# A change to a kernel

A Trainium2 kernel in raw Bass. Each change is traced through the code before it is run; then its result is given, and at the end why.

## The inputs

From the reference program:

~~~python
kernel_name = 'mk_decoder_postln_d1_seqx_r8_ff77a2'
~~~

The reference program's inputs, by name, type and shape:

~~~text
x: float32 [128, 64, 128]
ctx_1024: float32 [128, 64, 128]
L0_attn_W_in: float32 [384, 128]
L0_attn_W_out: float32 [128, 128]
L0_attn_ln_g: float32 [128]
L0_attn_ln_b: float32 [128]
L0_xattn_ln1_g: float32 [128]
L0_xattn_ln1_b: float32 [128]
L0_xattn_ln2_g: float32 [128]
L0_xattn_ln2_b: float32 [128]
L0_xattn_Wq: float32 [128, 1024]
L0_xattn_Wkv: float32 [128, 2048]
L0_xattn_Wo: float32 [1024, 128]
L0_ffn_W1: float32 [8, 128, 512]
L0_ffn_b1: float32 [8, 512]
L0_ffn_W2: float32 [8, 512, 128]
L0_ffn_b2: float32 [8, 128]
L0_ffn_Wg: float32 [128, 8]
L0_ffn_bg: float32 [8]
~~~

## The kernel

This version passes the check below. Parts that the changes do not touch are left out, as marked.

~~~python
import concourse.bass as bass
from concourse import mybir
from contextlib import ExitStack
FFN_ROWS = 256
def ffn_tiles(tokens, experts):
    return (2 * tokens + experts * (FFN_ROWS - 1)) // FFN_ROWS
def decoder_layer(nc, x, ctx_in, w_in, w_out, ln_g, ln_b, ln1_g, ln1_b, ln2_g, ln2_b,
                  w_q, w_kv, w_o, expert_w, w_g, b_g, rot_cos, rot_sin, batch_of, eye,
                  before, expert_ids, region_base, row_ids, tile_ids, x_rows, y_rows, out):
    F32 = mybir.dt.float32
    BF16 = mybir.dt.bfloat16
    I32 = mybir.dt.int32
# ... lines 13 to 16 left out
    B, S, D = x.shape
    P = 128
# ... lines 19 to 26 left out
    ROT = D // 2
# ... lines 28 to 38 left out
    NF = ffn_tiles(N, E)
    ROW = D + 2
    RING, W_RING, X_SLOTS = 4, 8, 8
    ZT = 4
    NZ = NT // ZT
    QS_SCALE = 1.0 / HD ** 0.5
    x_t = x.rearrange("(t b) s d -> t (b s) d", b=BT)
    ctx_t = ctx_in.rearrange("(t b) s d -> t (b s) d", b=BT)
    out_z = out.rearrange("(t b) s d -> t (b s) d", b=BT)
    ctx = ExitStack()
    with ctx:
        def sb(name, shape, dt=F32):
            return ctx.enter_context(nc.sbuf_tensor(name, shape, dt))
        def pb(name):
            return ctx.enter_context(nc.psum_tensor(name, [P, 512], F32))
        def sem(name):
            return ctx.enter_context(nc.semaphore(name))
        ident = sb("ident", [P, P])
        cosb = sb("cosb", [P, ROT])
        sinb = sb("sinb", [P, ROT])
        member = sb("member", [P, BT])
        m_half = sb("m_half", [P, ZT])
        gcol = sb("gcol", [P, 1])
        bcol = sb("bcol", [P, 1])
        g_ctx = sb("g_ctx", [P, 1])
# ... lines 64 to 70 stand in the diff
        value_w = sb("value_w", [P, H, D])
        win_raw = sb("win_raw", [P, 3, D])
        wout_raw = sb("wout_raw", [P, D])
        wq_raw = sb("wq_raw", [P, H * HD])
        wkv_raw = sb("wkv_raw", [P, 2 * H * HD])
        wo_raw = sb("wo_raw", [P, H // 2, D])
        wqT = sb("wqT", [P, H // 2, D])
        wkT = sb("wkT", [P, H // 2, D])
        wvT = sb("wvT", [P, H // 2, D])
        X_RING = 4
        x_raw = sb("x_raw", [P, X_RING, D])
        c_raw = sb("c_raw", [P, X_RING, D])
        st_in = sb("st_in", [P, 2, 2, 6])
        mv_in = sb("mv_in", [P, 2, 2, 2])
        ve_in = sb("ve_in", [P, 2, 2])
# ... lines 86 to 92 stand in the diff
        se_qk = sb("se_qk", [P, 2, 2])
        rs_qk = sb("rs_qk", [P, 2, 2])
        turned = sb("turned", [P, 2, 2, ROT])
        kv_prod = sb("kv_prod", [P, 2, D])
        k_pick = sb("k_pick", [P, 2, BT])
        yT = sb("yT", [P, 2, P])
        z1 = sb("z1", [P, 2, D])
        st_z1 = sb("st_z1", [P, 2, 6])
        mv_z1 = sb("mv_z1", [P, 2, 2])
        ve_z1 = sb("ve_z1", [P, 2, 2])
        rs_z1 = sb("rs_z1", [P, 2, 2])
        l_hat = sb("l_hat", [P, 2, D])
        KV_RING = 4
        kv_hi = sb("kv_hi", [P, KV_RING, BT, D], F32R)
        kv_lo = sb("kv_lo", [P, KV_RING, BT, D], F32R)
        kvT = sb("kvT", [P, 4, 4, S])
        lT_hi = sb("lT_hi", [P, 2, 2, P], F32R)
        lT_lo = sb("lT_lo", [P, 2, 2, P], F32R)
        u_sb = sb("u_sb", [P, 2, 2 * BT, H, S])
        tT = sb("tT", [P, 2, H, P])
        z2 = sb("z2", [P, 2, D])
        st_z2 = sb("st_z2", [P, 2, 6])
        mv_z2 = sb("mv_z2", [P, 2, 2])
        ve_z2 = sb("ve_z2", [P, 2, 1])
        rs_z2 = sb("rs_z2", [P, 2, 1])
# ... lines 118 to 205 left out
        def A_QKV(j):
            return chain_bank(j)[:, 0:3 * D]
        def A_XT(j):
            return chain_bank(j)[:, 384:512]
# ... lines 210 to 217 left out
        B_GATE = ps_b[:, 144:144 + E]
        KV_BACK = ps_b[:, 256:512]
        F_XT = [ps_o[:, 0:T], ps_a[:, 0:T]]
        F_H = [ps_s, [ps_pT, ps_b]]
        F_Y = [ps_t[:, 0:TB * D], ps_u[:, 0:TB * D]]
        def KVT(j):
            return (ps_pT if 2 <= j < 4 else ps_u)[:, 0:BT * P]
        def U_BANK(n):
            return ps_t if n < 8 and n % 2 else ps_u
        s_norm = sem("s_norm")
        s_rot = sem("s_rot")
        s_lat = sem("s_lat")
        s_gate = sem("s_gate")
        s_place = sem("s_place")
        s_ident = sem("s_ident")
        s_win = sem("s_win")
        s_wq = sem("s_wq")
        s_wk = sem("s_wk")
        s_wv = sem("s_wv")
        s_wo = sem("s_wo")
        half_set = sem("half_set")
        win_kept = sem("win_kept")
        prep_ps = sem("prep_ps")
        prep_act = sem("prep_act")
# ... lines 242 to 249 stand in the diff
        x2T_ps x2T_done gate_ps logits_done gexp_done top_done top_at_done den_i_done
# ... lines 251 to 258 stand in the diff
         x2_done, x2T_ps, x2T_done, gate_ps, logits_done, gexp_done,
         top_done, top_at_done, den_i_done, weight_done, atf_done, picked_done, mask_done, seen_done, rows_kept,
         rids_kept, rank_ps, pos_all_done, pos_sel_done, pos_f_done, pos_done, pad_ready, cnt_ps, tab,
         tab_ready, f_xT_ps, f_x_upper_done, f_xT_done, f_w_upper_done, f_w1_hi_done, f_w1_lo_done, f_h_ps, f_h_done, f_y_ps, f_yb_done, f_id_done, f_y_done, e_sum_done, e_z_done, e_stats,
         e_moments, e_eps, e_rstd, e_nm_done, e_out_done) = [sem(n) for n in names]
        s_out = [sem("s_out0"), sem("s_out1")]
        x_routed = [sem("x_routed0"), sem("x_routed1")]
        PAD_RING = 4
        pad_filled = [sem(f"pad_filled{q}") for q in range(PAD_RING)]
        dump_filled = sem("dump_filled")
        f_in = [sem(f"f_in{q}") for q in range(X_SLOTS)]
        fw_in = [sem(f"fw_in{q}") for q in range(W_RING)]
        y_routed = [sem(f"y_routed{q}") for q in range(RING)]
        e_in = [sem(f"e_in{q}") for q in range(RING)]
        def count(n):
            return max(n, 0) if isinstance(n, int) else n
        def settle(eng):
            eng.nop(nofuse=True)
        LAST = NT + 4
        def periods(eng, period):
            for t in range(LAST + 1):
                period(t, t % 4)
        def turns(n, step, by):
            for i in range(n):
# ... lines 283 to 292 left out
        def on(t, lag):
            return not isinstance(t, int) or 0 <= t + lag < NT
# ... lines 295 to 300 left out
        banks = [ps_s[0], ps_s[1], ps_pT, ps_b, ps_t]
        BANKS = len(banks)
# ... lines 303 to 315 left out
        def job_bank(at):
            if at < EARLY:
                return banks[at % BANKS]
            return ps_t if at == EARLY + 1 else ps_o
        def prep_kept(at):
            if at in DVE_JOBS:
                return prep_dve, DVE_JOBS.index(at) + 1
            return prep_act, ACT_JOBS.index(at) + 1
        block = ctx.enter_context(nc.Block())
        @block.sync
        def _(sp):
            def load(j):
                q = j % X_RING
                sp.wait_ge(z1_done, count(j - (X_RING - 1)))
                sp.wait_ge(c_hat_done, count(j - (X_RING - 1)))
# ... lines 331 to 346 left out
            pad_rows = pad_row[:].rearrange("p (o d) -> p o d", o=1).to_broadcast([P, TB, ROW])
# ... lines 348 to 351 left out
            def clear(n):
                q = n % PAD_RING
                sp.wait_ge(pad_filled[q], 16 * (n // PAD_RING))
                sp.dma_start(regions[n * P:(n + 1) * P], pad_row[:].rearrange("p (o d) -> p o d", o=1).to_broadcast([P, E, ROW])
# ... lines 356 to 403 left out
        def _(pool):
# ... lines 405 to 415 left out
            pool.dma_start(bg_sb[:], b_g.rearrange("(o d) -> o d", o=1).to_broadcast([P, E])).then_inc(s_gate, 16)
            def rstd(var, ve, rs, eps, moments, n_moments, eps_done, rstd_done, j):
                pool.wait_ge(moments, n_moments)
                nc.gpsimd.tensor_tensor(ve, var, eps[:, 0:var.shape[-1]], ALU.add).then_inc(eps_done, 1)
                pool.wait_ge(eps_done, j + 1)
                nc.gpsimd.tensor_tensor(rs, ve, m_half[:, 0:rs.shape[-1]], ALU.pow).then_inc(rstd_done, 1)
            def scale(t, k):
                n, sl = t * 4 + k, k % 2
                pool.wait_ge(inv_done, n + 1)
                pool.wait_ge(pT_ps, count(n - 1))
                nc.gpsimd.tensor_tensor(
                    probs_n[:, sl], probs[:, sl],
                    inv_sum[:, sl, :].rearrange("p (u o) -> p u o", o=1).to_broadcast([P, UP, P]),
                    ALU.mult).then_inc(p_done, 1)
            def route(j, q, sl):
                pool.wait_ge(rows_kept, j + 1)
                pool.wait_ge(rids_kept, j + 1)
                pool.wait_ge(weight_done, j + 1)
                pool.wait_ge(pos_done, j + 1)
                pool.wait_ge(pad_filled[j % PAD_RING], 16 * (j // PAD_RING + 1))
                settle(pool)
                pool.indirect_dma_start(
                    out=x_rows, out_offset=bass.IndirectOffsetOnAxis(ap=pos_i[:, q, sl:sl + 1].bitcast(U32), axis=0),
                    in_=routed[:, q, sl], in_offset=None, bounds_check=E * CAP - 1,
                    oob_is_err=False).then_inc(x_routed[q], 16)
            def in_rstds(j):
                q = j % 2
                rstd(mv_in[:, q, :, 1], ve_in[:, q], rs_in[:, q], eps_ln, in_moments, 2 * j + 2, in_eps, in_rstd, j)
            def z1_rstds(j):
                q = j % 2
                rstd(mv_z1[:, q, 1:2].to_broadcast([P, 2]), ve_z1[:, q], rs_z1[:, q], eps_x1, z1_moments, j + 1, z1_eps, z1_rstd, j)
# ... lines 447 to 452 stand in the diff
                pool.wait_ge(kvT_ps, count(j - 1))
                nc.gpsimd.tensor_scalar(c_hat[:, q], c_raw[:, j % X_RING], mv_in[:, q, 1, 0:1], rs_in[:, q, 1:2],
                                        ALU.subtract, ALU.mult).then_inc(c_hat_done, 1)
            def latent_hat(j):
                q = j % 2
                pool.wait_ge(z1_rstd, j + 1)
                nc.gpsimd.tensor_scalar(l_hat[:, q], z1[:, q], mv_z1[:, q, 0:1], rs_z1[:, q, 1:2],
                                        ALU.subtract, ALU.mult).then_inc(l_hat_done, 1)
            def period(t, c):
                p = c % 2
                for k in range(UNITS):
                    if k == 0 and on(t, -2):
                        rstd(mv_z2[:, p, 1:2], ve_z2[:, p], rs_z2[:, p], eps_ln, z2_moments, t - 1, z2_eps, z2_rstd, t - 2)
                    if on(t, 0):
                        scale(t, k)
                    if k == 0 and on(t, 5):
                        in_rstds(t + 5)
                    if k == 0 and on(t, 4):
                        z1_rstds(t + 4)
                    if k == 1 and on(t, 5):
# ... lines 473 to 478 stand in the diff
                        route(t - 4, p, 0)
                    if k == 1 and on(t, -5):
                        route(t - 5, 1 - p, 1)
            pool.wait_ge(half_set, 7)
            in_rstds(0)
# ... lines 484 to 491 stand in the diff
            z1_rstds(1)
# ... lines 493 to 499 stand in the diff
            latent_hat(2)
# ... lines 501 to 506 stand in the diff
            def ffn(i, q):
                pool.wait_ge(f_y_done, TB * (i + 1))
                settle(pool)
                pool.wait_ge(f_id_done, i + 1)
                for b in range(TB):
                    settle(pool)
                    pool.indirect_dma_start(
                        out=y_rows, out_offset=bass.IndirectOffsetOnAxis(ap=f_id[:, q % RING, b:b + 1].bitcast(U32), axis=0),
                        in_=f_y[:, q % RING, b], in_offset=None, bounds_check=2 * N - 1, oob_is_err=False).then_inc(y_routed[q % RING], 16)
            turns(NF, ffn, W_RING)
            def last(g, q):
                if not isinstance(g, int) or g < NZ:
                    pool.wait_ge(e_in[q], (g + (RING - q)) * (16 // RING))
                    pool.wait_ge(e_out_done, count(ZT * g - ZT * (RING - 1)))
                    nc.gpsimd.tensor_tensor(e_z[:, q, 0:ZT // 2], e_y[:, q, 0, 0:ZT // 2], e_y[:, q, 1, 0:ZT // 2],
                                            ALU.add).then_inc(e_sum_done, 1)
                if not isinstance(g, int) or g:
                    o = (q - 1) % RING
                    rstd(e_mv[:, o, :, 1], e_ve[:, o], e_rs[:, o], eps_out, e_moments, ZT * g, e_eps, e_rstd, g - 1)
            turns(NZ, last, RING)
            last(NZ, 0)
        @block.scalar
        def _(act):
            act.dma_start(win_raw[:], w_in.rearrange("(c p) d -> p c d", p=P)).then_inc(s_win, 16)
            act.dma_start(wout_raw[:], w_out).then_inc(s_win, 16)
            act.dma_start(gcol[:], ln_g.rearrange("(p o) -> p o", o=1)).then_inc(s_norm, 16)
            act.dma_start(bcol[:], ln_b.rearrange("(p o) -> p o", o=1)).then_inc(s_norm, 16)
            act.dma_start(cosb[:], rot_cos).then_inc(s_rot, 16)
            act.dma_start(sinb[:], rot_sin).then_inc(s_rot, 16)
            act.dma_start(member[:], batch_of).then_inc(s_rot, 16)
            def keep_prepared(at):
                kind, g, dst = jobs[at]
# ... lines 539 to 545 stand in the diff
                elif kind == "m":
                    nc.scalar.activation(heads_of(g, score_hi[:]), bank[:].rearrange("p (c d) -> p c d", c=4), ACT.Copy,
                                         scale=QS_SCALE).then_inc(prep_act, 1)
                else:
# ... lines 550 to 556 stand in the diff
                act.wait_ge(qkv_ps, j + 1)
                act.wait_ge(sq_done, 2 * j)
                nc.scalar.activation(qkv[:, q], A_QKV(j), ACT.Copy).then_inc(qkv_done, 1)
                for i in range(2):
                    nc.scalar.activation(sq_junk[:, i], A_QKV(j)[:, i * D:(i + 1) * D], ACT.Square,
                                         accum_out=ss_qk[:, q, i:i + 1]).then_inc(sq_done, 1)
            def keep_kvT(j):
                own = j % 4
                act.wait_ge(kvT_ps, j + 1)
                l_part, c_part = (KVT(j)[:, i * P:(i + 1) * P].rearrange("p (b s) -> p b s", b=BT) for i in range(2))
                nc.scalar.activation(kvT[:, own, 0:4:2], l_part, ACT.Identity, scale=g_lat[:, 0:1],
                                     bias=b_lat[:, 0:1]).then_inc(kvT_done, 1)
                nc.scalar.activation(lT_hi[:, own // 2, own % 2], KVT(j)[:, 0:P], ACT.Identity, scale=g_lat[:, 0:1],
                                     bias=b_lat[:, 0:1]).then_inc(kvT_done, 1)
                nc.scalar.activation(kvT[:, own, 1:4:2], c_part, ACT.Identity, scale=g_ctx[:, 0:1],
                                     bias=b_ctx[:, 0:1]).then_inc(kvT_done, 1)
            def keep_rows(j):
                act.wait_ge(kv_ps, j + 1)
                act.wait_ge(t_ps, count(4 * (j - 3)))
                nc.scalar.activation(kv_hi[:, j % KV_RING], KV_BACK.rearrange("p (b d) -> p b d", b=BT),
                                     ACT.Copy).then_inc(kv_hi_done, 1)
            def keep_u(n):
                h, pair = 2 * (n % 8), n // 8 % 2
                act.wait_ge(u_ps, n + 1)
                nc.scalar.activation(u_sb[:, pair, :, h:h + 2, :].rearrange("p n h s -> p h n s"),
                                     U_BANK(n)[:].rearrange("p (h n s) -> p h n s", h=2, s=S), ACT.Copy).then_inc(u_done, 1)
# ... lines 583 to 590 left out
            def round_pT(t, k):
# ... lines 592 to 594 left out
                nc.scalar.activation(pT_hi[:, ss], ps_pT[:], ACT.Copy).then_inc(pT_hi_done, 1)
            def keep_t(t, k, p):
# ... lines 597 to 601 left out
                nc.scalar.activation(tT[:, pp, hf * HH:(hf + 1) * HH, b * S:(b + 1) * S],
                                     ps_t[:].rearrange("p (h q) -> p h q", q=S), ACT.Copy).then_inc(t_done, 1)
            def period(t, c):
                p = c % 2
                p3, p2, p1 = (p + 3) % 2, p, (p + 1) % 2
                for k in range(UNITS):
# ... lines 608 to 621 left out
                    if k == 3 and on(t, -2):
                        act.wait_ge(x2T_ps, t - 1)
                        nc.scalar.activation(x2T[:, p], B_XT, ACT.Copy).then_inc(x2T_done, 1)
# ... lines 625 to 635 left out
            act.wait_ge(s_norm, 32)
# ... lines 637 to 671 left out
            def upper_weights(i, q):
                act.wait_ge(f_w_upper_done, i + 1)
                nc.scalar.activation(f_w1_hi[:, q % 2], f_w_upper[:, q % 2], ACT.Copy).then_inc(f_w1_hi_done, 1)
# ... lines 675 to 686 left out
            def last(g, q):
                act.wait_ge(e_nm_done, g + 1)
                act.wait_ge(s_out[q % 2], (g - q % 2) * 8)
                for c in range(ZT):
                    nc.scalar.activation(e_out[:, q % 2, c], e_z[:, q, c], ACT.Identity, scale=e_rs[:, q, c:c + 1],
# ... lines 692 to 698 left out
        def _(dve):
# ... lines 700 to 704 left out
            def keep_prepared(at):
                kind, g, dst = jobs[at]
                bank = job_bank(at)
                if kind == "m":
                    dve.wait_ge(prep_act, ACT_JOBS.index(at) + 1)
                    nc.vector.scalar_tensor_tensor(heads_of(g, score_lo[:]), bank[:].rearrange("p (c d) -> p c d", c=4), QS_SCALE,
                                                   heads_of(g, score_hi[:]).bitcast(F32), ALU.mult, ALU.subtract).then_inc(prep_dve, 1)
                    return
                dve.wait_ge(prep_ps, at + 1)
                if kind == "t":
                    nc.vector.tensor_copy(dst, bank[:]).then_inc(prep_dve, 1)
                else:
                    nc.vector.tensor_copy(dst, bank[:].rearrange("p (c d) -> p c d", c=4)).then_inc(prep_dve, 1)
            def in_sums(j):
                dve.wait_ge(x_in[j % X_RING], 16 * (j // X_RING + 1))
                settle(dve)
                nc.vector.bn_stats(st_in[:, j % 2, 0], x_raw[:, j % X_RING]).then_inc(in_stats, 1)
                dve.wait_ge(c_in[j % X_RING], 16 * (j // X_RING + 1))
                settle(dve)
                nc.vector.bn_stats(st_in[:, j % 2, 1], c_raw[:, j % X_RING]).then_inc(in_stats, 1)
            def in_mean(j, i):
                dve.wait_ge(in_stats, 2 * j + i + 1)
                settle(dve)
                nc.vector.bn_aggr(mv_in[:, j % 2, i], st_in[:, j % 2, i]).then_inc(in_moments, 1)
            def in_hats(j):
# ... lines 730 to 735 stand in the diff
                pairs = qk(j).rearrange("p w (i two) -> p w i two", two=2)
                trn = turned[:, j % 2].rearrange("p w (i two) -> p w i two", two=2)
                sn = sinb[:].rearrange("p (o i two) -> p o i two", o=1, two=2)
# ... lines 739 to 757 stand in the diff
                dve.wait_ge(at_ps, j + 1)
                for b in range(BT):
                    nc.vector.tensor_scalar(yT[:, j % 2, b * S:(b + 1) * S], A_QT(j)[:, b * S:(b + 1) * S],
                                            A_AT(j)[:, b:b + 1], None, ALU.mult).then_inc(yT_done, 1)
            def z1_sum(j):
                dve.wait_ge(wo_ps, j + 1)
                dve.wait_ge(qk_rstd, j + 1)
                nc.vector.scalar_tensor_tensor(z1[:, j % 2], A_O(j), rs_qk[:, j % 2, 0:1], x_raw[:, j % X_RING], ALU.mult, ALU.add).then_inc(z1_done, 1)
            def z1_sums(j):
                dve.wait_ge(z1_done, j + 1)
                settle(dve)
                nc.vector.bn_stats(st_z1[:, j % 2], z1[:, j % 2]).then_inc(z1_stats, 1)
            def z1_mean(j):
                dve.wait_ge(z1_stats, j + 1)
                settle(dve)
                nc.vector.bn_aggr(mv_z1[:, j % 2], st_z1[:, j % 2]).then_inc(z1_moments, 1)
            def x1_norm(j):
                dve.wait_ge(z1_rstd, j + 1)
                nc.vector.tensor_scalar(rows[:, j % ROWS_RING], z1[:, j % 2], mv_z1[:, j % 2, 0:1], rs_z1[:, j % 2, 0:1],
                                        ALU.subtract, ALU.mult).then_inc(x1_done, 1)
            def rows_low(j):
                dve.wait_ge(kv_hi_done, j + 1)
                nc.vector.tensor_tensor(kv_lo[:, j % KV_RING], KV_BACK.rearrange("p (b d) -> p b d", b=BT),
                                        kv_hi[:, j % KV_RING].bitcast(F32), ALU.subtract).then_inc(kv_lo_done, 1)
            def split_latents(j):
# ... lines 783 to 785 left out
                nc.vector.tensor_tensor(lT_lo[:, pair, l].rearrange("p (b s) -> p b s", s=S), kvT[:, c3, 0:4:2],
                                        lT_hi[:, pair, l].bitcast(F32).rearrange("p (b s) -> p b s", s=S),
                                        ALU.subtract).then_inc(lT_done, 1)
            def period(t, c):
# ... lines 790 to 801 left out
                def keep_pT(k):
                    m, ss = t * 4 + (k - 1), (k - 1) % 2
                    dve.wait_ge(pT_hi_done, m + 1)
                    nc.vector.tensor_tensor(pT_lo[:, ss], ps_pT[:], pT_hi[:, ss].bitcast(F32), ALU.subtract).then_inc(pT_lo_done, 1)
                def z2_sum():
                    dve.wait_ge(o_ps, t - 1)
                    dve.wait_ge(x1_done, t - 1)
                    nc.vector.tensor_tensor(z2[:, p], ps_o[:, 0:D], rows[:, (t - 2) % ROWS_RING], ALU.add).then_inc(z2_done, 1)
# ... lines 810 to 817 left out
                def x2_norm():
                    dve.wait_ge(z2_rstd, t - 1)
                    nc.vector.tensor_scalar(rows[:, (t - 2) % ROWS_RING], z2[:, p], mv_z2[:, p, 0:1], rs_z2[:, p, 0:1],
                                            ALU.subtract, ALU.mult).then_inc(x2_done, 1)
                def gate_logits():
                    dve.wait_ge(gate_ps, t - 2)
                    nc.vector.tensor_tensor(logits[:, p3], B_GATE, bg_sb[:], ALU.add).then_inc(logits_done, 1)
# ... lines 825 to 828 left out
                def gate_shift():
                    dve.wait_ge(top_done, t - 2)
                    nc.vector.tensor_scalar(neg_top[:, p3], top[:, p3, 0:1], -1.0, None, ALU.mult).then_inc(neg_top_done, 1)
# ... lines 832 to 841 left out
                def gate_picked():
                    dve.wait_ge(atf_done, t - 2)
                    nc.vector.tensor_tensor(picked[:, p3], eids[:].rearrange("p (o e) -> p o e", o=1).to_broadcast([P, 2, E]),
                                            top_atf[:, p3].rearrange("p (s o) -> p s o", o=1).to_broadcast([P, 2, E]),
                                            ALU.is_equal).then_inc(picked_done, 1)
                def gate_mask():
                    dve.wait_ge(picked_done, t - 2)
                    nc.vector.tensor_tensor(mask[:, p3], picked[:, p3, 0], picked[:, p3, 1], ALU.add).then_inc(mask_done, 1)
                def seen_add():
                    dve.wait_ge(mask_done, t - 3)
                    dve.wait_ge(rank_ps, t - 4)
                    nc.vector.tensor_tensor(seen[:, 1 - p], seen[:, p], mask[:, p], ALU.add).then_inc(seen_done, 1)
                def route_rows():
                    dve.wait_ge(x_routed[p], (t - (p + 4)) * 16)
                    dve.wait_ge(den_i_done, t - 3)
                    nc.vector.tensor_scalar(routed[:, p, :, D], gexp[:, p], den_i[:, p, 0:1], 2.0,
                                            ALU.mult, ALU.mult).then_inc(weight_done, 1)
                    dve.wait_ge(x2_done, t - 3)
                    settle(dve)
                    nc.vector.tensor_copy(routed[:, p, :, 0:D],
                                          rows[:, one((t - 4) % ROWS_RING), :].to_broadcast([P, 2, D])).then_inc(rows_kept, 1)
                    nc.vector.tensor_copy(routed[:, p, :, D + 1:D + 2].bitcast(I32).rearrange("p s o -> p o s"),
                                          rids[:, one(t - 4), :]).then_inc(rids_kept, 1)
                def place_all():
                    dve.wait_ge(rank_ps, t - 3)
                    nc.vector.tensor_tensor(pos_all[:, p], B_RANK, rbase[:], ALU.add).then_inc(pos_all_done, 1)
                def place_picked():
                    dve.wait_ge(pos_all_done, t - 3)
                    nc.vector.tensor_tensor(pos_sel[:, p], picked[:, p], pos_all[:, p:p + 1].to_broadcast([P, 2, E]),
                                            ALU.mult).then_inc(pos_sel_done, 1)
                def place_sum():
                    dve.wait_ge(pos_sel_done, t - 3)
                    nc.vector.tensor_reduce(pos_f[:, p], pos_sel[:, p], axis=AX.X, op=ALU.add).then_inc(pos_f_done, 1)
# ... lines 875 to 901 left out
                    z1_sums(t + 4)
                if on(t, 4):
                    z1_mean(t + 4)
                if t < 2:
                    keep_prepared(EARLY + 5 if t else EARLY + 1)
                if on(t, 0):
                    row_max(1)
                if unit_on(t, -1):
                    keep_pT(0)
                if on(t, -3):
                    gate_logits()
                if on(t, -2):
                    x2_norm()
                if on(t, -3):
                    gate_top()
                if on(t, 5):
                    in_hats(t + 5)
                if on(t, -3):
                    gate_shift()
                if on(t, 0):
                    inverse_sum(1)
                if on(t, 4):
                    x1_norm(t + 4)
                if unit_on(t, 0):
# ... lines 926 to 931 stand in the diff
                    gate_top_at()
                if on(t, 0):
                    inverse_sum(2)
                if on(t, -4):
                    place_all()
                if t == 0:
                    keep_prepared(EARLY + 3)
                if unit_on(t, 1):
                    keep_pT(2)
                if on(t, 0):
                    row_max(3)
                if on(t, -3):
                    gate_inverse()
                if on(t, 5):
                    rot_turn(t + 5)
                if on(t, -3):
                    gate_ids()
                if on(t, 5):
                    rot_cos_part(t + 5)
                if on(t, -3):
                    gate_picked()
                if on(t, 5):
                    rot_add(t + 5)
                if on(t, 5):
# ... lines 956 to 964 left out
                    gate_mask()
                if on(t, -4):
                    place_int()
                if unit_on(t, 2):
                    keep_pT(3)
                if on(t, 5):
                    scale_queries(t + 5)
            def stats(j):
                dve.wait_ge(c_hat_done, count(j - 1))
                in_sums(j)
                in_mean(j, 0)
                in_mean(j, 1)
            def rotate(j):
                rot_turn(j)
                rot_cos_part(j)
                rot_add(j)
            def pick(j):
                pick_keys(j)
                kv_product(j)
            def residual(j):
                z1_sum(j)
                z1_sums(j)
                z1_mean(j)
            stats(0)
# ... lines 989 to 994 stand in the diff
            rotate(0)
            keep_prepared(1)
            stats(2)
            pick(0)
            rotate(1)
            scale_queries(0)
            pick(1)
            residual(0)
            keep_prepared(3)
            scale_queries(1)
            x1_norm(0)
            residual(1)
            keep_prepared(5)
# ... lines 1008 to 1016 stand in the diff
            pick(2)
            keep_prepared(8)
            rotate(3)
            rows_low(0)
            scale_queries(2)
            pick(3)
            residual(2)
            stats(4)
            scale_queries(3)
# ... lines 1026 to 1031 stand in the diff
            nc.vector.tensor_copy(tri_bf[:], tri[:]).then_inc(pad_ready, 1)
            rotate(4)
            x1_norm(3)
            pick(4)
            split_latents(2)
            scale_queries(4)
            periods(dve, period)
            steps = [0]
            def then(ins):
                steps[0] += 1
                ins.then_inc(tab, 1)
                dve.wait_ge(tab, steps[0])
            dve.wait_ge(cnt_ps, 1)
            dve.wait_ge(pad_ready, 5)
            then(nc.vector.tensor_scalar(cnt_up[:], B_RANK[0:1], float(T - 1), None, ALU.add))
            then(nc.vector.tensor_copy(cnt_i[:], cnt_up[:]))
            then(nc.vector.tensor_scalar(nt_i[:], cnt_i[:], T.bit_length() - 1, None, ALU.arith_shift_right))
            then(nc.vector.tensor_copy(nt_f[:], nt_i[:]))
            then(nc.vector.tensor_tensor_scan(cum_nt[:], ones_row[:], nt_f[:], 0.0, ALU.mult, ALU.add))
            over_tiles = lambda ap: ap.rearrange("p (o e) -> p o e", o=1).to_broadcast([1, NF, E])
            then(nc.vector.tensor_tensor(past[:], over_tiles(cum_nt[:]),
                                         tids[:].rearrange("p (i o) -> p i o", o=1).to_broadcast([1, NF, E]), ALU.is_le))
            then(nc.vector.tensor_tensor(past_nt[:], past[:], over_tiles(nt_f[:]), ALU.mult))
            then(nc.vector.tensor_reduce(ex_f[:], past[:], axis=AX.X, op=ALU.add))
            then(nc.vector.tensor_reduce(start_f[:], past_nt[:], axis=AX.X, op=ALU.add))
            then(nc.vector.tensor_scalar(valid_f[:], ex_f[:], E - 0.5, float(T), ALU.is_lt, ALU.mult))
            then(nc.vector.tensor_tensor(blk_f[:], tids[:], start_f[:], ALU.subtract))
            then(nc.vector.tensor_tensor(blk_v[:], blk_f[:], valid_f[:], ALU.mult))
            then(nc.vector.scalar_tensor_tensor(base_f[:], ex_f[:], float(CAP), blk_v[:], ALU.mult, ALU.add))
# ... lines 1061 to 1063 left out
            def rowsT(i, q):
# ... lines 1065 to 1070 left out
                nc.vector.tensor_tensor(f_xT_lo[:, q % 2], F_XT[q % 2], f_x_upper[:, q % 2], ALU.subtract).then_inc(f_xT_done, 1)
            def split_weights(i, q):
# ... lines 1073 to 1078 left out
                nc.vector.tensor_tensor(f_w1_lo[:, q % 2], f_w[q][:, 0:F], f_w_upper[:, q % 2], ALU.subtract).then_inc(f_w1_lo_done, 1)
            def result(i, q):
                dve.wait_ge(f_y_ps, i + 1)
                dve.wait_ge(f_y_done, count(TB * i - TB))
                nc.vector.tensor_tensor(f_yb[:, q % 2], F_Y[q % 2].rearrange("p (b d) -> p b d", d=D),
                                        f_w[q][:, B2_AT:B2_AT + D].rearrange("p (o d) -> p o d", o=1).to_broadcast([P, TB, D]),
                                        ALU.add).then_inc(f_yb_done, 1)
# ... lines 1086 to 1088 left out
                for b in range(TB):
                    nc.vector.scalar_tensor_tensor(f_y[:, q % RING, b], f_yb[:, q % 2, b], f_x[:, q, b, D:D + 1],
                                                   f_x[:, q, b, 0:D], ALU.mult, ALU.add).then_inc(f_y_done, 1)
# ... lines 1092 to 1101 left out
            def last(g, q):
                if not isinstance(g, int) or g < NZ:
# ... lines 1104 to 1106 left out
                    nc.vector.tensor_tensor(e_z[:, q, ZT // 2:ZT], e_y[:, q, 0, ZT // 2:ZT], e_y[:, q, 1, ZT // 2:ZT],
                                            ALU.add).then_inc(e_z_done, 1)
# ... lines 1109 to 1117 left out
                if not isinstance(g, int) or g:
                    o = (q - 1) % RING
                    dve.wait_ge(e_rstd, g)
                    nc.vector.scalar_tensor_tensor(e_nm[:, o], e_mv[:, o, :, 0], -1.0, e_rs[:, o], ALU.mult, ALU.mult).then_inc(e_nm_done, 1)
# ... lines 1122 to 1124 left out
        def _(pe):
            pe.wait_ge(s_ident, 16)
            pe.wait_ge(s_win, 32)
            def prepare(at):
                kind, what, _ = jobs[at]
                bank = job_bank(at)
# ... lines 1131 to 1150 left out
                for c in range(4):
                    o = bank[:, c * P:(c + 1) * P]
# ... lines 1153 to 1200 left out
                pe.wait_ge(pT_hi_done, m + 1)
                pe.wait_ge(kv_lo_done, m // 4 + 1)
                pe.wait_ge(t_done, m)
                nc.tensor.matmul(ps_t[:], kv_hi[:, own, b], pT_hi[:, ss], start=True, stop=False)
                nc.tensor.matmul(ps_t[:], kv_lo[:, own, b], pT_hi[:, ss], start=False, stop=False)
                pe.wait_ge(pT_lo_done, m + 1)
                nc.tensor.matmul(ps_t[:], kv_hi[:, own, b], pT_lo[:, ss], start=False, stop=True).then_inc(t_ps, 1)
            def latents_part(n):
                pair = n // 8 % 2
                if n % 4 == 0:
                    tiles = min(n // 4 + 2, NT) if n >= 8 else 2
                    pe.wait_ge(lT_done, tiles)
                    pe.wait_ge(kvT_done, 3 * tiles)
                pe.wait_ge(u_done, n if n >= 8 else count(n - 1))
                l_hi = lT_hi[:, pair].rearrange("p l s -> p (l s)")
                l_lo = lT_lo[:, pair].rearrange("p l s -> p (l s)")
                for j in range(2):
                    h = 2 * (n % 8) + j
                    u = U_BANK(n)[:, j * 2 * P:(j + 1) * 2 * P]
                    nc.tensor.matmul(u, score_hi[:, h], l_hi, start=True, stop=False)
                    nc.tensor.matmul(u, score_hi[:, h], l_lo, start=False, stop=False)
                    last = nc.tensor.matmul(u, score_lo[:, h], l_hi, start=False, stop=True)
                last.then_inc(u_ps, 1)
            def turn_x(j):
                pe.wait_ge(x_hat_done, j + 1)
# ... lines 1226 to 1233 stand in the diff
                nc.tensor.transpose(A_QT(j), qkv[:, j % 2, 0:D], ident[:])
                nc.tensor.matmul(A_AT(j), kv_prod[:, j % 2], k_pick[:, j % 2], start=True, stop=True).then_inc(at_ps, 1)
            def project(j):
                pe.wait_ge(yT_done, 2 * j + 2)
                nc.tensor.matmul(A_O(j), yT[:, j % 2], woutT[:], start=True, stop=True).then_inc(wo_ps, 1)
            def turn_latents(j):
                pe.wait_ge(l_hat_done, j + 1)
                pe.wait_ge(c_hat_done, j + 1)
                pe.wait_ge(kvT_done, 3 * j)
                nc.tensor.transpose(KVT(j)[:, 0:P], l_hat[:, j % 2], ident[:])
                last = nc.tensor.transpose(KVT(j)[:, P:2 * P], c_hat[:, j % 2], ident[:])
                last.then_inc(kvT_ps, 1)
            def turn_rows_back(j):
                pe.wait_ge(kv_lo_done, min(j, 2))
                for b in range(BT):
                    last = nc.tensor.transpose(KV_BACK[:, b * D:(b + 1) * D],
                                               kvT[:, j % 4, 2 * b:2 * b + 2].rearrange("p n s -> p (n s)"), ident[:])
                last.then_inc(kv_ps, 1)
            def period(t, c):
                p = c % 2
                p3, p1 = (p + 3) % 2, (p + 1) % 2
                for k in range(UNITS):
                    if on(t, 0):
                        score(t, k, c)
# ... lines 1258 to 1286 left out
                        pe.wait_ge(pos_all_done, count(t - 3))
                        pe.wait_ge(kv_lo_done, min(t + 3, NT))
                        nc.tensor.transpose(B_XT, rows[:, (t - 2) % ROWS_RING], ident[:]).then_inc(x2T_ps, 1)
                    if k == 2 and on(t, 5):
                        make_qkv(t + 5)
                    if k and unit_on(t, k - 2):
                        weigh(t, k, p)
                    if k == 1 and on(t, 5):
                        turn_x(t + 5)
                    if k == 1 and on(t, 2):
                        pe.wait_ge(logits_done, count(t - 2))
                        turn_rows_back(t + 2)
                    if k == 3 and on(t, 4):
                        pe.wait_ge(u_done, 4 * t + 12)
                        turn_latents(t + 4)
                    if k == 3 and on(t, 5):
                        turn_queries(t + 5)
                    if t == 0 and k == 0:
                        prepare(EARLY)
                        prepare(EARLY + 1)
                    if t == 0 and k:
                        prepare(EARLY + 1 + k)
                    if t == 1 and k == 0:
                        prepare(EARLY + 5)
# ... lines 1311 to 1317 stand in the diff
            turn_queries(0)
            prepare(2)
            turn_queries(1)
            pe.wait_ge(prep_act, 1)
            project(0)
            prepare(3)
            project(1)
            prepare(4)
            prepare(5)
            turn_latents(0)
            prepare(6)
            turn_latents(1)
            turn_x(2)
            prepare(7)
            make_qkv(2)
            turn_x(3)
            prepare(8)
            make_qkv(3)
            for kept in range(5, EARLY):
                pe.wait_ge(*prep_kept(kept))
            latents_part(0)
            turn_rows_back(0)
            latents_part(1)
            turn_queries(2)
# ... lines 1342 to 1461 left out
~~~

## The check

Each version is built for the chip and then run in the instruction-level simulator with its race detector on. The run must end, and the outputs must be finite and agree with the reference within bounds. A version can fail by a data race, a semaphore race, a deadlock, NaN or inf, wrong values, a read of memory that it has not written, or a refusal by the build. The simulator fills memory that was never written with NaN and refuses most reads of bytes that still belong to an earlier tile. The race detector takes semaphore waits and drains, with what follows from them, as order. Queue order serves between TensorE's matmuls and transposes, except in the row-tile case below; on another engine it does not order a compute instruction's write after an earlier compute instruction's read, whatever the distance. It also counts as data races, when nothing orders them, two engines on one PSUM bank and 32-partition quadrant, reads included; two matmuls from different row tiles of one tiling mode into one bank and quadrant; and two Pool instructions in which different Q7 cores both read or both write the same 16 partitions, the cores being counted from each operand's start partition. A wait on an engine's compute instruction covers its earlier compute instructions. Most reads of SBUF or PSUM bytes last written under another tensor's name are refused, padding included.

## Change 1, to the kernel above

~~~diff
--- before.py
+++ after.py
@@ -64,7 +64,8 @@
         b_ctx = sb("b_ctx", [P, 1])
         g_lat = sb("g_lat", [P, 1])
         b_lat = sb("b_lat", [P, 1])
-        winT = sb("winT", [P, 3 * D])
+        winT_hi = sb("winT_hi", [P, 3 * D], F32R)
+        winT_lo = sb("winT_lo", [P, 3 * D], F32R)
         woutT = sb("woutT", [P, D])
         score_hi = sb("score_hi", [P, H, D], F32R)
         score_lo = sb("score_lo", [P, H, D], F32R)
@@ -86,7 +87,9 @@
         rs_in = sb("rs_in", [P, 2, 2])
         x_hat = sb("x_hat", [P, 2, D])
         c_hat = sb("c_hat", [P, 2, D])
-        xnT = sb("xnT", [P, 2, D])
+        xn_full = sb("xn_full", [P, 2, D])
+        xnT_hi = sb("xnT_hi", [P, 2, D], F32R)
+        xnT_lo = sb("xnT_lo", [P, 2, D], F32R)
         qkv = sb("qkv", [P, 2, 3 * D])
         sq_junk = sb("sq_junk", [P, 2, D])
         ss_qk = sb("ss_qk", [P, 2, 2])
@@ -242,8 +245,8 @@
         prep_dve = sem("prep_dve")
         x_in = [sem(f"x_in{q}") for q in range(X_RING)]
         c_in = [sem(f"c_in{q}") for q in range(X_RING)]
-        names = """in_stats in_moments in_eps in_rstd x_hat_done c_hat_done xT_ps xnT_done qkv_ps qkv_done sq_done
-        qk_eps qk_rstd rot_turned rot_cosed rot_done kvp_done pick_done at_ps yT_done wo_ps
+        names = """in_stats in_moments in_eps in_rstd x_hat_done c_hat_done xT_ps xnT_done xn_full_done xnT_lo_done qkv_ps qkv_done sq_done
+        qk_eps qk_rstd rot_step kvp_done pick_done at_ps yT_done wo_ps
         neg_top_done g_lat_set kv_ps z1_done z1_stats z1_moments z1_eps z1_rstd x1_done l_hat_done
         kv_hi_done kv_lo_done kvT_ps kvT_done lT_done u_ps u_done s_ps max_done exp_done inv_done p_done pT_ps pT_hi_done pT_lo_done
         t_ps t_done o_ps z2_done z2_stats z2_moments z2_eps z2_rstd x2_done
@@ -251,8 +254,8 @@
         weight_done atf_done picked_done mask_done seen_done rows_kept rids_kept rank_ps pos_all_done pos_sel_done pos_f_done
         pos_done pad_ready cnt_ps tab tab_ready f_xT_ps f_x_upper_done f_xT_done f_w_upper_done f_w1_hi_done f_w1_lo_done f_h_ps f_h_done f_y_ps f_yb_done f_id_done f_y_done
         e_sum_done e_z_done e_stats e_moments e_eps e_rstd e_nm_done e_out_done""".split()
-        (in_stats, in_moments, in_eps, in_rstd, x_hat_done, c_hat_done, xT_ps, xnT_done, qkv_ps, qkv_done, sq_done,
-         qk_eps, qk_rstd, rot_turned, rot_cosed, rot_done, kvp_done, pick_done, at_ps, yT_done, wo_ps,
+        (in_stats, in_moments, in_eps, in_rstd, x_hat_done, c_hat_done, xT_ps, xnT_done, xn_full_done, xnT_lo_done, qkv_ps, qkv_done, sq_done,
+         qk_eps, qk_rstd, rot_step, kvp_done, pick_done, at_ps, yT_done, wo_ps,
          neg_top_done, g_lat_set, kv_ps, z1_done, z1_stats, z1_moments, z1_eps, z1_rstd, x1_done, l_hat_done,
          kv_hi_done, kv_lo_done, kvT_ps, kvT_done, lT_done, u_ps, u_done, s_ps, max_done, exp_done, inv_done,
          p_done, pT_ps, pT_hi_done, pT_lo_done, t_ps, t_done, o_ps, z2_done, z2_stats, z2_moments, z2_eps, z2_rstd,
@@ -447,6 +450,11 @@
             def qk_rstds(j):
                 q = j % 2
                 rstd(ss_qk[:, q], se_qk[:, q], rs_qk[:, q], eps_l2, sq_done, 2 * j + 2, qk_eps, qk_rstd, j)
+            def x_low(j):
+                q = j % 2
+                pool.wait_ge(xn_full_done, j + 1)
+                pool.wait_ge(xnT_done, j + 1)
+                nc.gpsimd.tensor_tensor(xnT_lo[:, q], xn_full[:, q], xnT_hi[:, q].bitcast(F32), ALU.subtract).then_inc(xnT_lo_done, 1)
             def ctx_hat(j):
                 q = j % 2
                 pool.wait_ge(in_rstd, j + 1)
@@ -473,6 +481,8 @@
                         ctx_hat(t + 5)
                     if k == 1 and on(t, 4):
                         latent_hat(t + 4)
+                    if k == 1 and on(t, 5):
+                        x_low(t + 5)
                     if k == 2 and on(t, 5):
                         qk_rstds(t + 5)
                     if k == 3 and on(t, -4):
@@ -484,8 +494,10 @@
             in_rstds(1)
             ctx_hat(0)
             ctx_hat(1)
+            x_low(0)
             qk_rstds(0)
             in_rstds(2)
+            x_low(1)
             qk_rstds(1)
             z1_rstds(0)
             latent_hat(0)
@@ -493,7 +505,9 @@
             latent_hat(1)
             in_rstds(3)
             ctx_hat(2)
+            x_low(2)
             qk_rstds(2)
+            x_low(3)
             ctx_hat(3)
             qk_rstds(3)
             z1_rstds(2)
@@ -501,6 +515,7 @@
             in_rstds(4)
             z1_rstds(3)
             latent_hat(3)
+            x_low(4)
             ctx_hat(4)
             qk_rstds(4)
             periods(pool, period)
@@ -539,7 +554,7 @@
                 bank = job_bank(at)
                 act.wait_ge(prep_ps, at + 1)
                 if kind == "in":
-                    nc.scalar.activation(winT[:], bank[:, 0:3 * D], ACT.Copy).then_inc(win_kept, 1)
+                    nc.scalar.activation(winT_hi[:], bank[:, 0:3 * D], ACT.Copy).then_inc(win_kept, 1)
                     nc.scalar.activation(woutT[:], bank[:, 3 * D:4 * D], ACT.Copy, scale=0.5).then_inc(prep_act, 1)
                 elif kind == "t":
                     nc.scalar.activation(dst, bank[:], ACT.Copy).then_inc(prep_act, 1)
@@ -550,7 +565,7 @@
                     nc.scalar.activation(dst, bank[:].rearrange("p (c d) -> p c d", c=4), ACT.Copy).then_inc(prep_act, 1)
             def x_turned(j):
                 act.wait_ge(xT_ps, j + 1)
-                nc.scalar.activation(xnT[:, j % 2], A_XT(j), ACT.Identity, scale=gcol[:, 0:1],
+                nc.scalar.activation(xnT_hi[:, j % 2], A_XT(j), ACT.Identity, scale=gcol[:, 0:1],
                                      bias=bcol[:, 0:1]).then_inc(xnT_done, 1)
             def keep_qkv(j):
                 q = j % 2
@@ -730,6 +745,10 @@
                 dve.wait_ge(in_rstd, j + 1)
                 nc.vector.tensor_scalar(x_hat[:, j % 2], x_raw[:, j % X_RING], mv_in[:, j % 2, 0, 0:1], rs_in[:, j % 2, 0:1],
                                         ALU.subtract, ALU.mult).then_inc(x_hat_done, 1)
+            def x_full(j):
+                dve.wait_ge(xnT_done, j + 1)
+                nc.vector.tensor_scalar(xn_full[:, j % 2], A_XT(j), gcol[:, 0:1], bcol[:, 0:1],
+                                        ALU.mult, ALU.add).then_inc(xn_full_done, 1)
             def qk(j):
                 return qkv[:, j % 2, 0:2 * D].rearrange("p (w d) -> p w d", w=2)[:, :, 0:ROT]
             def rot_turn(j):
@@ -739,19 +758,19 @@
                 dve.wait_ge(qkv_done, j + 1)
                 for i in range(2):
                     nc.vector.tensor_tensor(trn[:, :, :, i], pairs[:, :, :, 1 - i],
-                                            sn[:, :, :, i].to_broadcast([P, 2, ROT // 2]), ALU.mult).then_inc(rot_turned, 1)
+                                            sn[:, :, :, i].to_broadcast([P, 2, ROT // 2]), ALU.mult).then_inc(rot_step, 1)
             def rot_cos_part(j):
-                dve.wait_ge(rot_turned, 2 * j + 2)
+                dve.wait_ge(rot_step, 4 * j + 2)
                 nc.vector.tensor_tensor(qk(j), qk(j), cosb[:].rearrange("p (o d) -> p o d", o=1).to_broadcast([P, 2, ROT]),
-                                        ALU.mult).then_inc(rot_cosed, 1)
+                                        ALU.mult).then_inc(rot_step, 1)
             def rot_add(j):
-                dve.wait_ge(rot_cosed, j + 1)
-                nc.vector.tensor_tensor(qk(j), qk(j), turned[:, j % 2], ALU.add).then_inc(rot_done, 1)
+                dve.wait_ge(rot_step, 4 * j + 3)
+                nc.vector.tensor_tensor(qk(j), qk(j), turned[:, j % 2], ALU.add).then_inc(rot_step, 1)
             def pick_keys(j):
                 dve.wait_ge(qk_rstd, j + 1)
                 nc.vector.tensor_scalar(k_pick[:, j % 2], member[:], rs_qk[:, j % 2, 1:2], None, ALU.mult).then_inc(pick_done, 1)
             def kv_product(j):
-                dve.wait_ge(rot_done, j + 1)
+                dve.wait_ge(rot_step, 4 * j + 4)
                 nc.vector.tensor_tensor(kv_prod[:, j % 2], qkv[:, j % 2, D:2 * D], qkv[:, j % 2, 2 * D:3 * D],
                                         ALU.mult).then_inc(kvp_done, 1)
             def scale_queries(j):
@@ -926,6 +945,8 @@
                     keep_pT(1)
                 if on(t, 0):
                     row_max(2)
+                if on(t, 5):
+                    x_full(t + 5)
                 if on(t, 2):
                     rows_low(t + 2)
                 if on(t, -3):
@@ -989,6 +1010,11 @@
             stats(1)
             in_hats(0)
             in_hats(1)
+            dve.wait_ge(s_norm, 32)
+            x_full(0)
+            dve.wait_ge(prep_act, 1)
+            nc.vector.tensor_tensor(winT_lo[:], banks[0][:, 0:3 * D], winT_hi[:].bitcast(F32), ALU.subtract).then_inc(win_kept, 1)
+            x_full(1)
             dve.wait_ge(s_lat, 64)
             nc.vector.tensor_scalar(g_lat[:], g_lat[:], (1 + EPS_LN) ** -0.5, None, ALU.mult).then_inc(g_lat_set, 1)
             dve.wait_ge(s_rot, 48)
@@ -1008,9 +1034,11 @@
             stats(3)
             in_hats(2)
             x1_norm(1)
+            x_full(2)
             keep_prepared(6)
             split_latents(0)
             in_hats(3)
+            x_full(3)
             rotate(2)
             keep_prepared(7)
             split_latents(1)
@@ -1026,6 +1054,7 @@
             rows_low(1)
             x1_norm(2)
             in_hats(4)
+            x_full(4)
             residual(3)
             dve.wait_ge(s_gate, 32)
             dve.wait_ge(s_place, 64)
@@ -1226,8 +1255,11 @@
                 pe.wait_ge(z1_done, count(j if j >= FILL else j - 1))
                 nc.tensor.transpose(A_XT(j), x_hat[:, j % 2], ident[:]).then_inc(xT_ps, 1)
             def make_qkv(j):
-                pe.wait_ge(xnT_done, j + 1)
-                nc.tensor.matmul(A_QKV(j), xnT[:, j % 2], winT[:], start=True, stop=True).then_inc(qkv_ps, 1)
+                pe.wait_ge(xn_full_done, j + 1)
+                nc.tensor.matmul(A_QKV(j), xnT_hi[:, j % 2], winT_hi[:], start=True, stop=False)
+                nc.tensor.matmul(A_QKV(j), xnT_hi[:, j % 2], winT_lo[:], start=False, stop=False)
+                pe.wait_ge(xnT_lo_done, j + 1)
+                nc.tensor.matmul(A_QKV(j), xnT_lo[:, j % 2], winT_hi[:], start=False, stop=True).then_inc(qkv_ps, 1)
             def turn_queries(j):
                 pe.wait_ge(kvp_done, j + 1)
                 pe.wait_ge(pick_done, j + 1)
@@ -1311,7 +1343,7 @@
             prepare(0)
             turn_x(0)
             turn_x(1)
-            pe.wait_ge(win_kept, 1)
+            pe.wait_ge(win_kept, 2)
             make_qkv(0)
             make_qkv(1)
             prepare(1)
~~~

### Trace

1. Hunks in order.
   - SBUF: `winT` [P,3D] becomes `winT_hi` and `winT_lo` in F32R. `xnT` [P,2,D] becomes `xn_full` (F32), `xnT_hi` and `xnT_lo` (F32R).
   - Semaphores: adds `xn_full_done` and `xnT_lo_done`. `rot_turned`, `rot_cosed` and `rot_done` merge into `rot_step`.
   - Pool: a new `x_low(j)` reads `xn_full` and `xnT_hi`, writes `xnT_lo`. It is called in `period` at k==1 and in the fill for 0 to 4.
   - ACT: job "in" writes `winT_hi`; `x_turned` writes `xnT_hi`.
   - DVE: a new `x_full(j)` reads `A_XT(j)` and writes `xn_full`, in the fill and in `period`. A one-time subtraction from `banks[0]` writes `winT_lo` and increments `win_kept`.
   - DVE: rotation waits are renumbered on `rot_step`.
   - PE: `make_qkv` becomes three matmuls with waits on `xn_full_done` and `xnT_lo_done`. The `win_kept` wait goes from 1 to 2.

2. Buffers and operands. With D = 128 (`A_QKV` spans 3*D and `A_XT` starts at 384), the weights grow by 1536 bytes per partition and the x tiles by 2048, 3584 in all. The whole total cannot be formed. Pool's `x_low` has only SBUF operands, so the Trainium skill's PSUM page rule that GpSimd cannot touch PSUM is kept. The PSUM reads sit on DVE, with one PSUM input each. The matmuls pair F32R with F32R. Nothing is refused here.

3. `winT_lo`. Does DVE meet ACT or PE on `banks[0]`? DVE waits `prep_act` 1, incremented by the `woutT` activation, ACT's second read of that bank, which also covers the earlier `winT_hi` write. The next preparation in `banks[0]` is at = 5, since BANKS = 5, and `prepare(5)` is issued after PE passed `pe.wait_ge(win_kept, 2)`. The value 2 needs both ACT's and DVE's increment, so neither can stand in for the other.

4. `x_full(j)` and its PSUM bank. ACT reads `A_XT(j)` and increments `xnT_done`; DVE waits `xnT_done` j+1 and reads; PE waits `xn_full_done` j+1 before writing `A_QKV(j)`. The three engines are in sequence. The scalars `gcol` and `bcol` are covered by `dve.wait_ge(s_norm, 32)`.

5. Slot reuse. For j = 2, `x_full(2)` overwrites `xn_full` slot 0, which Pool's `x_low(0)` read. `x_full(2)` waits `xnT_done` 3, which follows `turn_x(2)`, and that follows the wait `xnT_lo_done` 1 in `make_qkv(0)`. `x_low(2)` overwriting `xnT_lo` slot 0 is likewise behind `turn_x(2)`, issued after the last matmul of `make_qkv(0)`; the Trainium skill's TensorE page states that matmuls complete in program order. Both reuses are closed.

6. `rot_step`. For j = 0: two increments from `rot_turn`, wait 2, a third, wait 3, a fourth, and `kv_product(0)` waits 4. For j = 1, the `rot_turn` pair reaches 6 = 4*1+2, then 7 and 8. All increments come from DVE, and `rotate(1)` is traced after `pick(0)`. In `period`, turn, cos and add of one j follow each other. The counts agree, and no printed wait on the removed names remains.

7. First trip of the new chain. Pool runs `in_rstds(0)`, `in_rstds(1)`, `ctx_hat(0)`, `ctx_hat(1)`, `x_low(0)`. DVE runs `stats(0)`, `stats(1)`, `in_hats(0)`, `in_hats(1)`, `x_full(0)`, `winT_lo`, `x_full(1)`. PE passes `win_kept` 2, and `make_qkv(0)` gets `xn_full_done` 1 and `xnT_lo_done` 1 and finishes. ACT can then keep qkv 0, Pool can finish `qk_rstds(0)` after `sq_done` 2, and DVE can pass `rotate(0)`.

8. Second trip. Can `make_qkv(1)` get `xnT_lo_done` 2?
   - PE: the fill order is `make_qkv(0)`, `make_qkv(1)`, `prepare(1)`. PE stands at `pe.wait_ge(xnT_lo_done, 2)` before its third matmul.
   - Pool: the only incrementer is `x_low`. The order is `x_low(0)`, `qk_rstds(0)`, `in_rstds(2)`, `x_low(1)`. `in_rstds(2)` waits `in_moments` 2*2+2 = 6.
   - DVE: `in_mean` gives two increments per `stats`. `stats(0)` and `stats(1)` give 4, so 6 needs `stats(2)`. DVE's order is `rotate(0)`, `keep_prepared(1)`, `stats(2)`.
   - `keep_prepared(1)` waits `prep_ps` at+1 = 2. If job 1 were of kind "m", it would wait on ACT's copy of job 1, which itself waits `prep_ps` 2.
   - `prep_ps` 2 is the completion of `prepare(1)`, which PE issues after `make_qkv(1)`.

9. Does any line break that loop? The increment inside `prepare` is left out, but consumers wait at+1 per job, so only one is there after `prepare(0)`. The fill orders of PE, Pool and DVE over this stretch are all printed or in the diff. No second increment of `xnT_lo_done` or `in_moments` exists in them. Before the change `make_qkv(1)` waited only on `xnT_done` 2 from ACT, so Pool's place at `in_rstds(2)` did not matter. Now PE waits on Pool, Pool on DVE, and DVE on PE. No timing opens it.

10. Remaining fill, briefly. `x_low(2)` and `x_low(3)` follow `ctx_hat(2)`, but execution does not reach them. In `period`, `x_low(t+5)` depends on `x_full(t+5)` in the same period; that too lies beyond the stop.

11. Weighing. The bank reads, slot reuse and rotation counts are ordered. The cycle of step 8 is certain on every schedule and falls in the fill, before any output row is produced. The forecast is that the kernel stops with PE at `xnT_lo_done` 2, Pool at `in_moments` 6 and DVE at `prep_ps` 2.

Verdict before the run: it deadlocks (chance of passing: 3 in 100).

### Result

The version deadlocked.

~~~text
DeadlockException: Deadlock detected!
simulate(): machine quiescent with 18 timeline(s) still parked — deadlock:
  Core 0: PL waits for DVE, DVE waits for PE, PE waits for PL.
  The program has branches, so an instruction said to be still to come may never run.
  Core 0: PL is stuck at I-1796 (TensorTensor, kernel.py:422): in_moments (Sem125) is 4 and must be >= 6. DVE I-11699 (BNStatsAggregate, kernel.py:743) would add 1, but comes 6 instructions after I-11689, where DVE is stuck; 123 more instructions would add to it.
  Core 0: DVE is stuck at I-11689 (TensorCopy, kernel.p
~~~

## Trying a fix

Step 8 found it: Pool stands in `in_rstds(2)` with `in_moments` 4 of 6, ahead of `x_low(1)`. DVE's line is cut at `TensorCopy`, matching `keep_prepared(1)`. `x_low(1)` must precede `in_rstds(2)`; `x_low(4)` likewise should not stand behind `z1_rstds(3)`.

~~~diff
--- before.py
+++ after.py
@@ -496,7 +496,7 @@
             ctx_hat(1)
             x_low(0)
+            x_low(1)
             qk_rstds(0)
             in_rstds(2)
-            x_low(1)
             qk_rstds(1)
             z1_rstds(0)
@@ -514,7 +514,7 @@
             latent_hat(2)
             in_rstds(4)
+            x_low(4)
             z1_rstds(3)
             latent_hat(3)
-            x_low(4)
             ctx_hat(4)
             qk_rstds(4)
~~~

`x_low(1)` now needs only `x_full(1)` and ACT's `xnT_done` 2, both ahead of `rotate(0)`, so `make_qkv(1)` and `prepare(1)` can run. Moving `x_low(4)` adds no dependence: `z1_rstds(3)` already needs `residual(3)`, which follows `x_full(4)` on DVE. No count or space changes. The risk is a hidden loop through left-out PE or ACT lines, chiefly around `x_full(4)` standing before `residual(3)`, or in the periods. Chance of passing: 76 in 100.

The patched version passed the check.

The run confirms that with `x_low(1)` and `x_low(4)` both moved the fill and the periods end with outputs within bounds; the patched version was not run on a chip. The patch cures the fault and keeps the whole change, giving up only that `qk_rstds(0)` could start before `x_full(1)`. No printed line shows a loop at `x_low(4)`: that move guessed at left-out PE lines.

## Why change 1 failed

The deciding rule comes from the code: each engine meets its waits in issued order, so an increment issued behind a blocked wait cannot arrive. Before the change `make_qkv(1)` waited for ACT's `xnT_done` alone, and Pool's place at `in_rstds(2)` did not matter to it. The Trainium skill's page on hangs lists an unsatisfiable set of semaphore waits as a cause, so a chip would hang too, though that was not run.

The trace in hindsight. The forecast was right, and steps 8 and 9 decided it. Step 3 took job 0 as the "in" job in ACT's list, and step 4 did not look at the left-out `chain_bank`. Step 9 inferred the single `prep_ps` increment from its consumers, as the body of `prepare` is left out; the message supports that, since DVE is parked at a TensorCopy ahead of `stats(2)`. The passing run of the patched version settles, for the simulator only, the bank reads, slot reuse, `rot_step` counts and later `x_low` calls that the first run never reached.

To carry over. When a change makes one engine wait on a producer step in another engine's in-order stream, check for each trip, those of the fill included, that nothing issued before that step there waits, directly or through further engines, on work which the consumer's engine issues only after its new wait.
